# A change to a kernel

A Trainium2 kernel in raw Bass. Each change is traced through the code before it is run; then its result is given, and at the end why.

## The inputs

The reference program's inputs, by name, type and shape:

~~~text
x: float32 [8, 512, 256]
cond_256: float32 [8, 64]
L0_cond_q_right: float32 [4, 64]
L0_cond_spectral_gate: float32 [1, 1, 1, 64]
L0_ffn_W_in: float32 [256, 256]
L0_ffn_b_in: float32 [256]
L0_ffn_W_gate: float32 [256, 8]
L0_ffn_b_gate: float32 [8]
L0_ffn_W1: float32 [8, 256, 1024]
L0_ffn_b1: float32 [8, 1024]
L0_ffn_W2: float32 [8, 1024, 256]
L0_ffn_b2: float32 [8, 256]
L0_ffn_W_out: float32 [256, 256]
L0_ffn_b_out: float32 [256]
~~~

## The kernel

This version passes the check below. Parts that the changes do not touch are left out, as marked.

~~~python
import concourse.bass as bass
from concourse import mybir
from contextlib import ExitStack
def moe_program(nc, x, cond, q_right, gate, W_in, b_in, W_gate, b_gate, W1, b1, W2, b2, W_out, b_out, out):
    f32, f16, bf16, i32 = mybir.dt.float32, mybir.dt.float16, mybir.dt.bfloat16, mybir.dt.int32
    ALU, ACT, AX = mybir.AluOpType, mybir.ActivationFunctionType, mybir.AxisListType
    P = 128
    N, D = x.shape
    E, _, F = W1.shape
    KD, KF = D // P, F // P
    NT = N // P
    K = 2
    TS = 256
    H = TS // P
    NTILE = (K * N + E * (TS - 1)) // TS
    NA = NTILE * H
    CH = D // 4
    NCOND = cond.shape[0]
    XG = 4
    NG = NT // XG
    NP = NT // 2
# ... lines 22 to 27 left out
    with ctx:
        def sb(name, shape, dt):
            return ctx.enter_context(nc.sbuf_tensor(name, shape, dt))
        def sem(name):
            return ctx.enter_context(nc.semaphore(name))
        bank = [ctx.enter_context(nc.psum_tensor(f"bank{i}", [P, 512], f32)) for i in range(8)]
        FB = [bank[i] for i in (0, 1, 6, 7)]
        XB = [bank[i] for i in (2, 3)]
        YB = [bank[i] for i in (4, 5)]
        LB = [bank[i] for i in (6, 7)]
        LASTB = [bank[i] for i in (4, 3)]
        TB = [bank[i] for i in (2, 3)]
        ZB = [bank[i] for i in (0, 1, 4, 5)]
        w1s = sb("w1s", [P, E, 2, KD, F], f16)
        w2s = sb("w2s", [P, E, 2, KF, D], f16)
        ident = sb("ident", [P, P], f32)
# ... lines 44 to 47 left out
        before = sb("before", [P, P], f16)
        mask = sb("mask", [P, CH], f32)
        iota_row = sb("iota_row", [P, P], f32)
# ... lines 51 to 58 left out
        qsrc = sb("qsrc", [P, 4 + NCOND + 1], f32)
        wgr = sb("wgr", [P, KD, E], f32)
        brow = sb("brow", [E * KF + KD, P], f32)
        bgr = sb("bgr", [1, E], f32)
# ... lines 63 to 72 stand in the diff
        bT = sb("bT", [P, E * KF + KD], f32)
        bg = sb("bg", [P, E], f32)
        front1 = w1s[:, 1:E].bitcast(f32).rearrange("p e l k f -> p (e l k f)")
        front2 = w2s[:, 1:E].bitcast(f32).rearrange("p e l k f -> p (e l k f)")
        def cut1(at, n, pattern, **sizes):
            return front1[:, at:at + n].rearrange(pattern, **sizes)
        def cut2(at, n, pattern, **sizes):
            return front2[:, at:at + n].rearrange(pattern, **sizes)
        xin = cut1(0, NT * D, "p (t d) -> p t d", t=NT)
        zst = cut1(8192, 4 * 2 * D, "p (s c) -> p s c", s=4).bitcast(f16).rearrange(
            "p s (t l d) -> p s t l d", t=2, l=2)
        rt, weff, wefft = (cut1(10240 + i * KD * D, KD * D, "p (k d) -> p k d", k=KD) for i in range(3))
        binrep = cut1(11776, KD * P, "p (k d) -> p k d", k=KD)
        winr = cut1(12032, KD * D, "p (k d) -> p k d", k=KD)
        b3f = front1[0:3, 12544:12544 + 3 * D].rearrange("p (q d) -> p q d", q=3)
        b3r = front1[0:3, 13312:13312 + 3 * D // 2].bitcast(bf16).rearrange("p (q d) -> p q d", q=3)
        bin3 = front1[0:3, 13696:13696 + D].bitcast(bf16)
        xt_sb = cut2(0, NT * D, "p (i t k c) -> p i t k c", t=2, k=KD, c=P)
        xt_t = cut2(0, NT * D, "p (t k c) -> p t k c", k=KD, c=P)
# ... lines 92 to 101 left out
        cnt = sb("cnt", [P, 8, E], f32)
# ... lines 103 to 105 left out
        pick = sb("pick", [P, E, E], f32)
        etmp = sb("etmp", [P, E, E], f32)
# ... lines 108 to 114 left out
        tile_e = sb("tile_e", [1, NTILE], i32)
        te = front2[0:1, 8192:8192 + 2 * NTILE * E].rearrange("p (s a e) -> p s a e", s=2, a=NTILE)
        zss = sb("zss", [P, NT // 2], f32)
        xmax = sb("xmax", [P, NG + 2], f32)
# ... lines 119 to 123 left out
        bss = sb("bss", [P, E + 2], f32)
        binsq = sb("binsq", [P, KD], f32)
# ... lines 126 to 135 left out
        hf = sb("hf", [P, 1 + E], f32)
        hbr = sb("hbr", [P, 3, E], f32)
# ... lines 138 to 140 left out
        b1p = sb("b1p", [P, E, KF], f32)
        b1sq = sb("b1sq", [P, E, KF], f32)
        zj = sb("zj", [P, 2 * D], bf16)
        RAW = KD * F
        region = sb("region", [P, (3 * KF + 2 * KD) * TS + 4 * H * D + 2 * RAW], f32)
        midf = region[:, 0:KF * TS].rearrange("p (b c) -> p b c", b=4)
        xs = region[:, KF * TS:(KF + 2 * KD) * TS].bitcast(f16).rearrange("p (s l k t) -> p s l k t", s=2, l=2, k=KD)
        xsr = region[:, KF * TS:(KF + 2 * KD) * TS].bitcast(f16).rearrange("p (s m t) -> p s m t", s=2, m=2 * KD)
        mids = region[:, (KF + 2 * KD) * TS:(3 * KF + 2 * KD) * TS].bitcast(f16).rearrange(
            "p (s l b c) -> p s l b c", s=2, l=2, b=4)
        RG = (3 * KF + 2 * KD) * TS
        gx = region[:, RG:RG + 2 * H * D].bitcast(f16).rearrange("p (s h d) -> p s h d", s=2, h=H)
# ... lines 153 to 158 stand in the diff
        CT = 2
        NS = NT // CT
        SF = CT * K * D
# ... lines 162 to 164 left out
        def pairs(i):
            at = fin1[:, i * SF:(i + 1) * SF] if i < NF1 else fin2[:, (i - NF1) * SF:(i - NF1 + 1) * SF]
            return at.rearrange("p (t k d) -> p t k d", t=CT, k=K)
# ... lines 168 to 171 left out
        xres = [region[:, RR:RR + XC * D], region[:, RR + XC * D:RR + 2 * XC * D],
                w1s[:, 0].bitcast(f32).rearrange("p l k f -> p (l k f)"),
                w2s[:, 0].bitcast(f32).rearrange("p l k f -> p (l k f)")]
        def residual(i):
# ... lines 176 to 183 stand in the diff
        s_dc = sem("dve_chain")
        s_rep = sem("bias_replicas_ready")
        s_b3 = sem("bias_pieces_ready")
        s_n2 = sem("norm_squares_ready")
        s_root = sem("norm_roots_ready")
        s_rt = sem("rotation_ready")
        s_btp = sem("biases_transposed")
        s_bt = sem("biases_copied")
        s_wep = sem("weff_product")
        s_we = sem("weff_copied")
        s_wgp = sem("gate_product")
        s_wg = sem("gate_copied")
# ... lines 196 to 208 left out
        s_te = sem("tile_ranks_ready")
# ... lines 210 to 216 left out
        s_bsq = sem("b1_squared")
        s_xmx, s_xm1 = sem("x_max_ready"), sem("x_max_transposed")
# ... lines 219 to 245 left out
        x_t = x.rearrange("(t p) d -> p t d", p=P)
# ... lines 247 to 249 left out
        def quarter(j, i):
            if i < 2:
                return raw1[:, i, :], w1s[:, j, 0, i, :], w1s[:, j, 1, i, :], s12[:, j, 0:1].bitcast(f32)
            k = slice((i - 2) * KF // 2, (i - 1) * KF // 2)
# ... lines 254 to 258 left out
        def tiles(eng, step):
            for a in range(GT):
                step(a, a % 2, 0, a)
            with eng.Fori(1, E - 1) as g:
                for t in range(GT):
                    step(g * GT + t, t % 2, g, t)
            for a in range((E - 1) * GT, NTILE):
                step(a, a % 2, a // GT, a % GT)
        def combine(step):
# ... lines 268 to 290 stand in the diff
                e = sp.value_load(order_i[0:1, j:j + 1], min_val=0, max_val=E - 1)
                if j:
                    sp.wait_ge(s_wl, 4 * j - 2)
                sp.dma_start(raw1[:], W1[bass.ds(e, 1)].rearrange("e (k p) f -> p (e k) f", p=P)).then_inc(s_w1, 16)
            def load_w2(j):
                e = sp.value_load(order_i[0:1, j:j + 1], min_val=0, max_val=E - 1)
                if j:
                    sp.wait_ge(s_wl, 4 * j)
                sp.dma_start(raw2[:], W2[bass.ds(e, 1)].rearrange("e (k p) f -> p (e k) f", p=P)).then_inc(s_w2, 16)
                sp.dma_start(b2b[:, j, :], b2[bass.ds(e, 1), :].rearrange("e d -> (e d)").partition_broadcast(P)
                             ).then_inc(s_w2, 16)
            def turn(a):
                sp.wait_ge(s_g[a % 2], 16 * H * ((a + 1) // 2))
                if a >= 2:
                    sp.wait_ge(s_mp, 4 * (a - 1))
                for h in range(H):
                    sp.dma_start(xsr[:, a % 2, :, h * P:(h + 1) * P], gx[:, a % 2, h, :], transpose=True
                                 ).then_inc(s_xd[a % 2], 16)
            def load_residual():
                sp.wait_ge(s_wl, 4 * E)
                sp.wait_ge(s_yp, N // TS + 1)
# ... lines 312 to 314 left out
            def store_z(i):
                sp.wait_ge(s_zlo, i + 1)
# ... lines 317 to 320 left out
            sp.wait_ge(s_ord, 1)
# ... lines 322 to 325 left out
            sp.wait_ge(s_f[H - 1], 16)
# ... lines 327 to 339 left out
            sp.wait_ge(s_sc[0], 16 * H * ((NTILE + 1) // 2))
            sp.wait_ge(s_sc[1], 16 * H * (NTILE // 2))
            for i in range(NS):
                sp.dma_start(pairs(i), y_t[:, i * CT:(i + 1) * CT]).then_inc(s_yi[i], 16)
            sp.wait_ge(s_st, 16 * NS)
        @block.gpsimd
        def _(pool):
            chain = [0]
            def link(ins):
                chain[0] += 1
                ins.then_inc(s_pc, 1)
                pool.wait_ge(s_pc, chain[0])
# ... lines 352 to 363 stand in the diff
            g.tensor_copy(ident16[:], ident[:])
            g.memset(ones[:], 1.0)
            g.memset(ones16[:], 1.0)
            g.memset(ones3[:], 1.0)
            g.memset(wg[:], 0.0)
            g.iota(iota_row[:], [[1, P]], base=0, channel_multiplier=0, allow_small_or_imprecise_dtypes=True)
            g.iota(iota_e[:], [[1, E]], base=-E, channel_multiplier=0, allow_small_or_imprecise_dtypes=True)
            g.iota(t16[:], [[0, 2], [P, NT // 2]], base=1, channel_multiplier=1, allow_small_or_imprecise_dtypes=True)
            g.iota(iota16[:], [[1, P], [0, 2]], base=0, channel_multiplier=0, allow_small_or_imprecise_dtypes=True)
            g.iota(widx[:], [[1, K], [K * N // 2, 2]], base=0, channel_multiplier=0,
                   allow_small_or_imprecise_dtypes=True)
            g.iota(pad_row[:], [[P, NA]], base=K * N + 2, channel_multiplier=1,
# ... lines 376 to 381 stand in the diff
                hx = hf[:, 0:1]
                u, low, k2, k3, k4, k5 = (kk[:, i, j:j + 1] for i in range(6))
                link(g.tensor_copy(h12[:, j, :], hw[:, j, :]))
                link(g.tensor_scalar(u, h12[:, j, 0:1], hx, None, ALU.add))
                link(g.tensor_scalar(low, u, hbr[:, 1, j:j + 1], 0.0, ALU.subtract, ALU.max))
                link(g.tensor_scalar(k2, low, hbr[:, 2, j:j + 1], -1.0, ALU.subtract, ALU.mult))
                link(g.tensor_scalar(k3, h12[:, j, 0:1], k2, hzf[:, 1:2], ALU.add, ALU.add))
                link(g.tensor_scalar(k4, h12[:, j, 1:2], k2, 127.0 - 77.0, ALU.subtract, ALU.add))
                link(g.tensor_scalar(k5, k2, 127.0, None, ALU.add))
                link(g.tensor_scalar(cbits[:, :, 0, j:j + 1], kk[:, 3:6, j:j + 1], 1.0, 254.0, ALU.max, ALU.min))
                link(g.tensor_scalar(cbits[:, :, 1, j:j + 1], cbits[:, :, 0, j:j + 1], float(1 << 23), None,
                                     ALU.mult))
                g.tensor_tensor(b1p[:, j, :], bT[:, 0:E * KF].rearrange("p (e c) -> p e c", e=E)[
                    :, bass.ds(e, 1), :].rearrange("p e c -> p (e c)"),
                    cbits[:, 2, 1, j:j + 1].bitcast(f32).to_broadcast([P, KF]), ALU.mult).then_inc(s_tab, 1)
            def gather(a):
                for h in range(H):
                    at = src[:, 1, a * H + h:a * H + h + 1]
                    g.indirect_dma_start(out=gx[:, a % 2, h, :], out_offset=None, in_=zbuf,
                                         in_offset=bass.IndirectOffsetOnAxis(ap=at, axis=0)
                                         ).then_inc(s_g[a % 2] if a else s_f[h], 16)
            def scatter(a):
                for h in range(H):
                    pool.wait_ge(s_ys, a + 1 + h * (a == NTILE - 1))
                    at = dst[:, a * H + h:a * H + h + 1]
# ... lines 407 to 414 left out
            table(0)
            for a in range(NTILE):
                if a + 2 < NTILE:
# ... lines 418 to 422 left out
                if a % GT == 2 and a // GT + 1 < E:
                    table(a // GT + 1)
                if a:
                    scatter(a - 1)
            scatter(NTILE - 1)
            for i in range(NS):
                pool.wait_ge(s_o, i + 1)
                pool.dma_start(out_t[:, i * CT:(i + 1) * CT, :], residual(i)).then_inc(s_st, 16)
# ... lines 431 to 436 stand in the diff
                act.wait_ge(s_xtp, i + 1)
                s.activation(xt_sb[:, i].rearrange("p t k c -> p (t k c)"), TB[i % 2][:], ACT.Copy
                             ).then_inc(s_xt, 1)
            def exp(g):
                act.wait_ge(s_ml, g + 1)
                t = slice(g * LT, (g + 1) * LT)
                s.activation(ex[:, t], dl[:, t], ACT.Exp).then_inc(s_exp, 1)
# ... lines 444 to 470 left out
            for i in range(NP // 2):
                copy_xt(i)
# ... lines 473 to 483 stand in the diff
            z_out(0)
            exp(1)
            z_squares(0)
            for i in range(1, NP):
# ... lines 488 to 495 left out
            act.wait_ge(s_te, 1)
# ... lines 497 to 500 left out
            def tile(a, par, j):
                r = act.value_load(tile_e[0:1, a:a + 1], min_val=0, max_val=E - 1)
# ... lines 503 to 523 left out
            def copy_mix(i, par):
# ... lines 525 to 527 left out
                s.activation(zt[:, par].rearrange("p t k c -> p (t k c)"), bank[par][:], ACT.Copy).then_inc(s_zt, 1)
# ... lines 529 to 540 left out
        def _(dve):
            v = nc.vector
            chain = [0]
            def link(ins):
                chain[0] += 1
                ins.then_inc(s_dc, 1)
# ... lines 547 to 574 stand in the diff
            link(v.tensor_scalar(nrm[:, 6, :], nrm[:, 5, :], 0.5, None, ALU.mult))
# ... lines 576 to 604 stand in the diff
                link(v.tensor_scalar(hw[:, j], wn[:, j].bitcast(i32), 24, None, ALU.logical_shift_right))
                link(v.tensor_scalar(hk[:, j], hw[:, j], -1.0, 204.0, ALU.mult, ALU.add))
                v.tensor_scalar(s12[:, j], hk[:, j], 23, None, ALU.logical_shift_left).then_inc(s_s, 1)
                dve.wait_ge(s_s, j + 1)
            def piece(j, i):
# ... lines 610 to 636 stand in the diff
            def z_scale():
                dve.wait_ge(s_xm3, 1)
                v.tensor_copy(sqo[:, 1:1 + E], bank[5][:, 256:256 + E])
                link(v.tensor_scalar(zbd[:, 0:1], bank[5][:, 192:193], 2.0 * D, None, ALU.mult))
                link(v.tensor_tensor(zbd[:, 1:2], zbd[:, 0:1], bank[5][:, 257 + E:258 + E], ALU.mult))
                link(v.scalar_tensor_tensor(zbd[:, 2:3], bank[5][:, 256 + E:257 + E], 2.0, zbd[:, 1:2], ALU.mult,
# ... lines 643 to 647 left out
            def exponents():
                v.tensor_scalar(ho[:, 1:1 + E], sqo[:, 1:1 + E].bitcast(i32), 24, None, ALU.logical_shift_right)
                link(v.tensor_copy(hzf[:, 0:1], hz[:]))
                v.tensor_copy(hf[:, 1:1 + E], ho[:, 1:1 + E])
                v.tensor_scalar(hzf[:, 1:2], hzf[:, 0:1], 127.0 - 154.0, None, ALU.add)
                link(v.tensor_scalar(hzf[:, 2:3], hzf[:, 0:1], -77.0, None, ALU.add))
            def z_low(i):
                dve.wait_ge(s_zc, i + 1)
                for t in range(2):
                    last = v.scalar_tensor_tensor(zst[:, i % 4, t, 1, :], ZB[i % 4][:, t * D:(t + 1) * D],
                                                  sx[:, 0:1].bitcast(f32), zst[:, i % 4, t, 0, :], ALU.mult,
                                                  ALU.subtract)
                last.then_inc(s_zlo, 1)
            T3 = [P, LT, E]
            dve.wait_ge(s_wg, 1)
            for g in range(LG):
                t = slice(g * LT, (g + 1) * LT)
                ie = bc(iota_e[:].unsqueeze(1), T3)
                def wide(i):
                    return bc(mx[:, i, t].unsqueeze(2), T3)
                dve.wait_ge(s_lgt, g + 1)
                link(v.tensor_tensor(lg[:, t].rearrange("p (q b) e -> p q b e", q=LQ4),
                                     LB[g][:].rearrange("p (b q e) -> p q b e", b=LT // LQ4, q=LQ4)[:, :, :, 0:E],
                                     bc(bg[:].unsqueeze(1).unsqueeze(1), [P, LQ4, LT // LQ4, E]), ALU.add))
                link(v.tensor_reduce(mx[:, 0, t], lg[:, t], AX.X, ALU.max))
                v.tensor_tensor(dl[:, t], lg[:, t], wide(0), ALU.subtract).then_inc(s_ml, 1)
                dve.wait_ge(s_ml, g + 1)
                link(v.scalar_tensor_tensor(t3[:, t], dl[:, t], 0.0, ie, ALU.is_equal, ALU.mult))
# ... lines 676 to 682 stand in the diff
                link(v.tensor_tensor(t3[:, t], pr[:, t], wide(2), ALU.is_equal))
                link(v.tensor_tensor(t3[:, t], t3[:, t], ie, ALU.mult))
                link(v.tensor_reduce(mx[:, 1, t], t3[:, t], AX.X, ALU.min))
                link(v.tensor_tensor(oh[:, 1, t], ie, wide(1), ALU.is_equal))
# ... lines 687 to 692 stand in the diff
            E8 = [P, E, E]
            dve.wait_ge(s_rank, 1)
# ... lines 695 to 697 left out
            link(v.scalar_tensor_tensor(cnt[:, 0, :], incl[:, :, NT - 1], float(E), iota_e[:], ALU.mult, ALU.subtract))
            link(v.tensor_tensor(pre[:], bc(cnt[:, 0, :].unsqueeze(1), E8), bc(cnt[:, 0, :].unsqueeze(2), E8),
                                 ALU.is_gt))
            link(v.tensor_reduce(cnt[:, 1, :], pre[:], AX.X, ALU.add))
            link(v.tensor_tensor(pick[:], bc(iota_row[:, 0:E].unsqueeze(2), E8), bc(cnt[:, 1, :].unsqueeze(1), E8),
                                 ALU.is_equal))
            link(v.tensor_tensor(etmp[:], pick[:], bc(iota_row[:, 0:E].unsqueeze(1), E8), ALU.mult))
            link(v.tensor_reduce(cnt[:, 2, :], etmp[:], AX.X, ALU.add))
            v.tensor_copy(order_i[:], cnt[:, 2, :]).then_inc(s_ord, 1)
            z_low(2)
            v.tensor_tensor(sv[:], incl[:], rk[:, 0], ALU.add)
            link(v.tensor_scalar(cnti[:, 0, :], incl[:, :, NT - 1], float(TS - 1), None, ALU.add))
            link(v.tensor_scalar(cnti[:, 1, :], cnti[:, 0, :], TS.bit_length() - 1, None, ALU.logical_shift_right))
            link(v.tensor_copy(cnt[:, 3, :], cnti[:, 1, :]))
            link(v.tensor_tensor(etmp[:], pre[:], bc(cnt[:, 3, :].unsqueeze(1), E8), ALU.mult))
# ... lines 713 to 717 left out
            link(v.tensor_reduce(slot[:], ohs[:], AX.X, ALU.add))
# ... lines 719 to 722 left out
            for i in range(3, 6):
                z_low(i)
            NB = NT // 2
            for k in range(K):
# ... lines 727 to 729 left out
                v.tensor_tensor(ohb[:, k], bc(iota16[:].unsqueeze(1), [P, NB, P, 2]),
                                bc(u.unsqueeze(2), [P, NB, P, 2]), ALU.is_equal).then_inc(s_ohu, 1)
                z_low(6 + 3 * k)
                link(v.tensor_tensor(ohc[:], bc(iota16[:, 0:NA].unsqueeze(1), [P, NB, NA, 2]),
                                     bc(c.unsqueeze(2), [P, NB, NA, 2]), ALU.is_equal))
                z_low(7 + 3 * k)
# ... lines 736 to 754 stand in the diff
                                                                [P, 2 * K, NA]), ALU.is_gt, ALU.mult))
            link(v.tensor_reduce(ptmp[:], found.rearrange("p m c -> p c m"), AX.X, ALU.add))
            link(v.tensor_reduce(dsum[:], dhalf[:].rearrange("p m c -> p c m"), AX.X, ALU.add))
            link(v.scalar_tensor_tensor(dmap[:], ptmp[:], float(K), dsum[:], ALU.mult, ALU.add))
            link(v.scalar_tensor_tensor(ptmp[:], dmap[:], 0.0, pad_row[:], ALU.is_equal, ALU.mult))
            link(v.scalar_tensor_tensor(dst[:], dmap[:], -float(K), ptmp[:], ALU.add, ALU.add))
# ... lines 761 to 768 stand in the diff
            v.tensor_reduce(zmax[:, 0:1], zss[:], AX.X, ALU.max).then_inc(s_zn, 1)
            piece(0, 3)
            dve.wait_ge(s_zt1, 1)
            v.tensor_reduce(ztop[:], LB[0][0:1, 0:P], AX.X, ALU.max).then_inc(s_zt2, 1)
# ... lines 773 to 776 left out
            v.tensor_tensor(hf[:, 0:1], hzf[:, 3:4], hzf[:, 2:3], ALU.add).then_inc(s_ho, 1)
# ... lines 778 to 780 left out
            def y_out(a, par):
                r = dve.value_load(tile_e[0:1, a:a + 1], min_val=0, max_val=E - 1)
# ... lines 783 to 785 left out
                for h in range(H):
                    last = v.scalar_tensor_tensor(ysb[:, par, h, :], YB[par][:, h * D:(h + 1) * D],
# ... lines 788 to 790 left out
                last.then_inc(s_ys, 1)
            def tile(a, par, j):
                for b in range(4):
# ... lines 794 to 796 left out
                    v.tensor_tensor(mids[:, par, 1, b, :], midf[:, b, :], mids[:, par, 0, b, :],
                                    ALU.subtract).then_inc(s_mq, 1)
# ... lines 799 to 811 left out
            dve.wait_ge(s_te, 1)
# ... lines 813 to 823 left out
            dve.wait_ge(s_sc[0], NTILE // 2 * (16 * H))
            for h in range(H):
                dve.wait_ge(s_yp, NTILE + h)
# ... lines 827 to 830 left out
            def finish(i, par):
                dve.wait_ge(s_op, i + 1)
                dve.wait_ge(s_xb, i + 1)
                v.tensor_tensor(residual(i), bank[2 + par][:].rearrange("p (t d) -> p t d", t=CT), residual(i),
# ... lines 835 to 847 left out
            finish(NS - 1, 1)
        @block.tensor
# ... lines 850 to 858 stand in the diff
                if i >= 2:
                    pe.wait_ge(s_xt, i - 1)
                for t in range(2):
                    for k in range(KD):
                        last = tr(TB[i % 2][:, (t * KD + k) * P:(t * KD + k + 1) * P],
                                  xin[:, 2 * i + t, k * P:(k + 1) * P], ident[:])
                last.then_inc(s_xtp, 1)
            def logits_half(g):
                pe.wait_ge(s_xt, (g + 1) * NP // 2)
                for k in range(KD):
                    for q in range(LQ4):
                        t = g * LT + q * (LT // LQ4)
                        last = mm(LB[g][q * (P // LQ4):(q + 1) * (P // LQ4), :], wg[:, k, :],
                                  xt_t[:, t:t + LT // LQ4, k, :], start=(k == 0), stop=(k == KD - 1))
                last.then_inc(s_lgp, 1)
            def logits_t(g):
                pe.wait_ge(s_lgc, g + 1)
                for b in range(LT // LQ4):
                    last = tr(LB[g][:, b * P:(b + 1) * P], lgt[:, g, b * P:(b + 1) * P], ident[:])
                last.then_inc(s_lgt, 1)
            def z_pair(i):
                if i >= 4:
                    pe.wait_ge(s_zlo, i - 3)
                if i == 3:
                    pe.wait_ge(s_sx, 1)
                mm(ZB[i % 4][:], ones3[:], bin3[:], start=True, stop=False, skip_group_check=True)
                for t in range(2):
                    for k in range(KD):
                        last = mm(ZB[i % 4][:, t * D:(t + 1) * D], xt_sb[:, i, t, k, :], weff[:, k, :],
                                  start=False, stop=(k == KD - 1), skip_group_check=True)
                last.then_inc(s_zpr, 1)
            def rows_of_slots(k):
                pe.wait_ge(s_ohu, k + 1)
                pe.wait_ge(s_oh, k + 1)
                for t in range(NT):
                    half, i = divmod(t, NT // 2)
                    m = 2 * k + half
# ... lines 896 to 903 stand in the diff
                for kj in range(KD):
                    mm(bank[1][:, ki * D:(ki + 1) * D], rt[:, kj, ki * P:(ki + 1) * P], winr[:, kj, :],
                       start=(kj == 0), stop=(kj == KD - 1))
            for kd in range(KD):
                for kj in range(KD):
# ... lines 909 to 917 stand in the diff
                       start=(kd == 0), stop=(kd == KD - 1))
            pe.wait_ge(s_rep, 1)
# ... lines 920 to 926 stand in the diff
                pe.wait_ge(s_sq2, j + 1)
                mm(at, ones[:], wss[:], start=True, stop=True).then_inc(s_sp, 1)
# ... lines 929 to 949 stand in the diff
                    pe.wait_ge(s_m, LG)
                    m_et = m16[:].rearrange("p e t -> p (e t)")
# ... lines 952 to 960 left out
            tr(LB[0][0:1, 0:P], zmax[:, 0:1], ident[:]).then_inc(s_zt1, 1)
# ... lines 962 to 967 left out
            def first_layer(a, par, e, count, rank=None):
# ... lines 969 to 973 left out
                for b in range(4):
                    if later(a, 1):
                        pe.wait_ge(s_mf, a * 4 + (b - 3))
                    for c in range(2):
                        o = FB[b][:, c * TS:(c + 1) * TS]
                        for k in range(KD):
# ... lines 980 to 982 left out
                            last = mm(o, w1_at(e, 1, k, 2 * b + c), xs[:, par, 0, k, :], start=False,
                                      stop=(k == KD - 1))
                    last.then_inc(s_mp, 1)
                    if b == 1 and rank is not None:
                        norms(rank, XB[0][:, 0:2])
            def last_rows(e):
                pe.wait_ge(s_ys, NTILE - 2)
                pe.wait_ge(s_mq, NTILE * 4)
                for h in range(H):
                    for f in range(KF):
                        b, c = divmod(f, 2)
                        for l, w in ((0, 0), (1, 0), (0, 1)):
                            last = mm(LASTB[h][:, 0:D],
                                      mids[:, 0, l, b, c * TS + h * P:c * TS + (h + 1) * P], w2_at(e, w, f),
                                      start=(f == 0 and l == 0 and w == 0), stop=(f == KF - 1 and w == 1))
                    last.then_inc(s_yp, 1)
            def second_layer(a, par, e):
                if later(a, 2):
                    pe.wait_ge(s_ys, a - 1)
                for b in range(4):
                    pe.wait_ge(s_mq, a * 4 + (b + 1))
                    for c in range(2):
                        f = 2 * b + c
                        for l, w in ((0, 0), (1, 0), (0, 1)):
                            for h in range(H):
                                last = mm(YB[par][:, h * D:(h + 1) * D],
# ... lines 1009 to 1011 left out
                last.then_inc(s_yp, 1)
            def expert(a):
                return pe.value_load(tile_e[0:1, bass.ds(a, 1)], min_val=0, max_val=E - 1)
            def tile(a, par, g, t):
# ... lines 1016 to 1020 left out
                if later(a, 1):
                    last = expert(a - 1)
# ... lines 1023 to 1026 left out
            for h in range(H):
                pe.wait_ge(s_f[h], 16)
                for m in range(2 * KD):
                    at = m % KD * TS + h * P
                    last = tr(XB[m // KD][:].bitcast(f16)[:, at:at + P], gx[:, 0, h, m * P:(m + 1) * P], ident16[:])
            last.then_inc(s_r0p, 1)
            pe.wait_ge(s_te, 1)
            tiles(pe, tile)
            last_rows(expert(NTILE - 1))
            def project(i, par):
# ... lines 1037 to 1039 left out
                for t in range(CT):
                    for k in range(KD):
                        last = mm(bank[2 + par][:, t * D:(t + 1) * D], zt[:, par, t, k, :], wout[:, k, :],
                                  start=(k == 0), stop=(k == KD - 1))
                last.then_inc(s_op, 1)
            def mix_t(i, par):
                if i >= 2:
                    pe.wait_ge(s_zt, i - 1)
                for t in range(CT):
                    pe.wait_ge(s_z, i * CT + t + 1)
                    for k in range(KD):
                        last = tr(bank[par][:, (t * KD + k) * P:(t * KD + k + 1) * P],
                                  ztok[:, par, t, k * P:(k + 1) * P], ident[:])
                last.then_inc(s_zp, 1)
# ... lines 1054 to 1079 left out
~~~

## The check

Each version is built for the chip and then run in the instruction-level simulator with its race detector on. The run must end, and the outputs must be finite and agree with the reference within bounds. A version can fail by a data race, a semaphore race, a deadlock, NaN or inf, wrong values, a read of memory that it has not written, or a refusal by the build. The simulator fills memory that was never written with NaN and refuses most reads of bytes that still belong to an earlier tile.

## Change 1, to the kernel above

~~~diff
--- before.py
+++ after.py
@@ -63,10 +63,11 @@
         b2b = sb("b2b", [P, E, D], f32)
         boutb = sb("boutb", [P, D], f32)
         wout = sb("wout", [P, KD, D], f32)
-        lq = sb("lq", [P, 4, 4], f32)
+        sgn = sb("sgn", [P, 6, 4], f32)
+        lq = sb("lq", [P, 2, 4], f32)
         rq = sb("rq", [P, 4, 4], f32)
-        coef = sb("coef", [P, 4, 4], f32)
-        ctmp = sb("ctmp", [P, 4, 4], f32)
+        coef = sb("coef", [P, 2, 4], f32)
+        ctmp = sb("ctmp", [P, 2, 4, 4], f32)
         nrm = sb("nrm", [P, 8, 2], f32)
         qsq = sb("qsq", [P, 16], f32)
         wg = sb("wg", [P, KD, P // LQ4], f32)
@@ -153,6 +154,7 @@
         ysb = region[:, RG + 2 * H * D:RG + 4 * H * D].rearrange("p (s h d) -> p s h d", s=2, h=H)
         RR = RG + 4 * H * D
         raw1 = region[:, RR:RR + RAW].rearrange("p (k f) -> p k f", k=KD)
+        bpc = region[0:3, RR:RR + 2 * D].rearrange("p (s d) -> p s d", s=2)
         raw2 = region[:, RR + RAW:RR + 2 * RAW].rearrange("p (k d) -> p k d", k=KF)
         ohb = region[:, 0:K * P * NT // 2].bitcast(f16).rearrange("p (k b c q) -> p k b c q", k=K, c=P, q=2)
         oha = region[:, 4096:4096 + K * NA * NT // 2].bitcast(f16).rearrange("p (k b c q) -> p k b c q", k=K, c=NA, q=2)
@@ -176,8 +178,11 @@
             c, q = divmod(i, XC // CT)
             return xres[c][:, q * CT * D:(q + 1) * CT * D].rearrange("p (t d) -> p t d", t=CT)
         s_q, s_win, s_small, s_late = sem("q_loaded"), sem("win_loaded"), sem("small_loaded"), sem("late_loaded")
+        s_gt = sem("gate_loaded")
         s_x = [sem(f"x_loaded{i}") for i in range(NG)]
         s_w1, s_w2 = sem("w1_loaded"), sem("w2_loaded")
+        s_id = sem("identity_ready")
+        s_mask = sem("mask_ready")
         s_const = sem("constants_ready")
         s_pc = sem("pool_chain")
         s_lr = sem("quaternion_tables_ready")
@@ -268,23 +273,21 @@
             for i in range(NS):
                 step(i, i % 2)
         XB0 = 30
+        def load_channels(eng, half):
+            rows = slice(half * CH, (half + 1) * CH)
+            with nc.allow_non_contiguous_dma(reason="a few hundred words, one per channel"):
+                eng.dma_start(qsrc[rows, 4:4 + NCOND], cond.rearrange("c q -> q c")).then_inc(s_q, 16)
+                eng.dma_start(qsrc[rows, 0:4], q_right.rearrange("c q -> q c")).then_inc(s_q, 16)
+                eng.dma_start(qsrc[rows, 4 + NCOND:5 + NCOND], gate.rearrange("c q -> q c")).then_inc(s_gt, 16)
         @block.sync
         def _(sp):
-            for half in range(2):
-                rows = slice(half * CH, (half + 1) * CH)
-                with nc.allow_non_contiguous_dma(reason="a few hundred words, one per channel"):
-                    sp.dma_start(qsrc[rows, 0:4], q_right.rearrange("c q -> q c")).then_inc(s_q, 16)
-                    sp.dma_start(qsrc[rows, 4:4 + NCOND], cond.rearrange("c q -> q c")).then_inc(s_q, 16)
-                    sp.dma_start(qsrc[rows, 4 + NCOND:5 + NCOND], gate.rearrange("c q -> q c")).then_inc(s_q, 16)
+            load_channels(sp, 0)
             sp.dma_start(winr[:], W_in.rearrange("(k p) n -> p k n", p=P)).then_inc(s_win, 16)
             sp.dma_start(b3f[:, 0, :], b_in.partition_broadcast(3)).then_inc(s_win, 16)
-            sp.dma_start(xin[:, 0:XG], x_t[:, 0:XG, :]).then_inc(s_x[0], 16)
             sp.dma_start(wgr[:], W_gate.rearrange("(k p) n -> p k n", p=P)).then_inc(s_small, 16)
             sp.dma_start(brow[0:E * KF, :], b1.rearrange("e (c p) -> (e c) p", p=P)).then_inc(s_small, 16)
             sp.dma_start(brow[E * KF:E * KF + KD, :], b_in.rearrange("(k p) -> k p", p=P)).then_inc(s_small, 16)
             sp.dma_start(bgr[:], b_gate.rearrange("(a e) -> a e", a=1)).then_inc(s_small, 16)
-            for g in range(1, NG):
-                sp.dma_start(xin[:, g * XG:(g + 1) * XG], x_t[:, g * XG:(g + 1) * XG, :]).then_inc(s_x[g], 16)
             sp.dma_start(wout[:], W_out.rearrange("(k p) n -> p k n", p=P)).then_inc(s_late, 16)
             sp.dma_start(boutb[:], b_out.partition_broadcast(P)).then_inc(s_late, 16)
             def load_w1(j):
@@ -352,12 +355,13 @@
             g = nc.gpsimd
             link(g.memset(ident[:], 0.0))
             g.affine_select(out=ident[:], in_=ident[:], compare_op=ALU.not_equal, fill=1.0, base=0,
-                            pattern=[[-1, P]], channel_multiplier=1)
+                            pattern=[[-1, P]], channel_multiplier=1).then_inc(s_id, 1)
+            pool.wait_ge(s_id, 1)
             link(g.memset(mask[:], 0.0))
             link(g.affine_select(out=mask[:], in_=mask[:], compare_op=ALU.not_equal, fill=1.0, base=0,
                                  pattern=[[-1, CH]], channel_multiplier=1))
-            link(g.affine_select(out=mask[:], in_=mask[:], compare_op=ALU.not_equal, fill=1.0, base=-CH,
-                                 pattern=[[-1, CH]], channel_multiplier=1))
+            g.affine_select(out=mask[:], in_=mask[:], compare_op=ALU.not_equal, fill=1.0, base=-CH,
+                            pattern=[[-1, CH]], channel_multiplier=1).then_inc(s_mask, 1)
             link(g.memset(before[:], -1.0))
             link(g.affine_select(out=before[:], in_=before[:], compare_op=ALU.is_ge, fill=0.0, base=0,
                                  pattern=[[-1, P]], channel_multiplier=1))
@@ -376,6 +380,17 @@
                    allow_small_or_imprecise_dtypes=True)
             link(g.memset(scan_keep[:], 1.0))
             g.memset(scan_keep[:, :, 0:1], 0.0).then_inc(s_const, 1)
+            pool.wait_ge(s_win, 16 * 2)
+            for q in range(3):
+                link(g.tensor_copy(b3r[:, q, :], b3f[:, q, :]))
+                if q < 2:
+                    link(g.tensor_tensor(b3f[:, q + 1, :], b3f[:, q, :], b3r[:, q, :], ALU.subtract))
+            link(g.tensor_scalar(bpc[:, 0, :], b3r[:, 0, :], ident[0:3, 0:1], None, ALU.mult))
+            for q in range(1, 3):
+                link(g.tensor_scalar(bpc[:, 1, :], b3r[:, q, :], ident[0:3, q:q + 1], None, ALU.mult))
+                link(g.tensor_tensor(bpc[:, 0, :], bpc[:, 0, :], bpc[:, 1, :], ALU.add))
+            g.tensor_copy(bin3[:, 0:D], bpc[:, 0, :])
+            g.tensor_copy(bin3[:, D:2 * D], bpc[:, 0, :]).then_inc(s_b3, 1)
             def table(j):
                 e = pool.value_load(order_i[0:1, j:j + 1], min_val=0, max_val=E - 1)
                 pool.wait_ge(s_s, j + 1)
@@ -431,6 +446,9 @@
         @block.scalar
         def _(act):
             s = nc.scalar
+            load_channels(act, 1)
+            for g in range(NG):
+                act.dma_start(xin[:, g * XG:(g + 1) * XG], x_t[:, g * XG:(g + 1) * XG, :]).then_inc(s_x[g], 16)
             act.wait_ge(s_n2, 1)
             s.activation(nrm[:, 1, :], nrm[:, 0, :], ACT.Sqrt).then_inc(s_root, 1)
             def copy_xt(i):
@@ -473,11 +491,12 @@
             copy_logits(0)
             for i in range(NP // 2, NP):
                 copy_xt(i)
+                if i == 12:
+                    exp(0)
                 if i == 9:
                     act.wait_ge(s_we, 1)
                     s.activation(zj[:], weff.rearrange("p k d -> p (k d)"), ACT.Square,
                                  accum_out=bss[:, E + 1:E + 2]).then_inc(s_wsq, 1)
-            exp(0)
             copy_logits(1)
             act.wait_ge(s_sx, 1)
             act.wait_ge(s_wsq, 1)
@@ -547,28 +566,50 @@
                 dve.wait_ge(s_dc, chain[0])
             def bc(ap, shape):
                 return ap.to_broadcast(shape)
-            dve.wait_ge(s_q, 16 * 6)
+            link(v.memset(sgn[:], 1.0))
+            flat = sgn[:].rearrange("p r m -> p (r m)")
+            for at, n in ((1, 3), (7, 1), (9, 1), (14, 1)):
+                v.memset(flat[:, at:at + n], -1.0)
+            for rows, at, n in ((slice(0, CH), 17, 3), (slice(0, CH), 23, 1), (slice(CH, P), 18, 1),
+                                (slice(CH, P), 21, 1)):
+                last = v.memset(flat[rows, at:at + n], -1.0)
+            link(last)
+            dve.wait_ge(s_q, 16 * 4)
+            def row(first, rows, r):
+                t = qsrc[rows, first:first + 4].rearrange("p (c d) -> p c d", d=2)
+                return t[:, ::(-1 if r & 2 else 1), ::(-1 if r & 1 else 1)]
+            for half in range(2):
+                rows = slice(half * CH, (half + 1) * CH)
+                for k in range(2):
+                    v.tensor_copy(lq[rows, k, :].rearrange("p (c d) -> p c d", d=2), row(4, rows, 2 * k + half))
+            for j in range(4):
+                last = v.tensor_copy(rq[:, j, :].rearrange("p (c d) -> p c d", d=2), row(0, slice(0, P), j))
+            last.then_inc(s_lr, 1)
+            dve.wait_ge(s_lr, 1)
+            v.tensor_tensor(rq[:], rq[:], sgn[:, 0:4, :], ALU.mult)
+            link(v.tensor_tensor(lq[:], lq[:], sgn[:, 4:6, :], ALU.mult))
+            link(v.tensor_tensor(ctmp[:], bc(lq[:].unsqueeze(2), [P, 2, 4, 4]), bc(rq[:].unsqueeze(1), [P, 2, 4, 4]),
+                                 ALU.mult))
+            link(v.tensor_reduce(coef[:], ctmp[:], AX.X, ALU.add))
+            dve.wait_ge(s_mask, 1)
+            v.tensor_tensor(rt.rearrange("p k (i c) -> p (k i) c", i=4), bc(mask[:].unsqueeze(1), [P, 8, CH]),
+                            bc(coef[:].rearrange("p k i -> p (k i)").unsqueeze(2), [P, 8, CH]), ALU.mult
+                            ).then_inc(s_rt, 1)
             link(v.tensor_tensor(qsq[:, 0:4 + NCOND], qsrc[:, 0:4 + NCOND], qsrc[:, 0:4 + NCOND], ALU.mult))
             v.tensor_reduce(nrm[:, 2, 0:1], qsq[:, 0:4], AX.X, ALU.add)
             link(v.tensor_reduce(nrm[:, 2, 1:2], qsq[:, 4:4 + NCOND], AX.X, ALU.add))
             v.tensor_scalar(nrm[:, 0, :], nrm[:, 2, :], 1e-8, None, ALU.add).then_inc(s_n2, 1)
-            LQ = [[0, -1, -2, -3], [1, 0, -3, 2], [2, 3, 0, -1], [3, -2, 1, 0]]
-            RQ = [[0, 1, 2, 3], [-1, 0, -3, 2], [-2, 3, 0, -1], [-3, -2, 1, 0]]
-            for table, first, signs in ((lq, 4, LQ), (rq, 0, RQ)):
-                for i in range(4):
-                    for j in range(4):
-                        q = signs[i][j]
-                        last = v.tensor_scalar(table[:, i, j:j + 1], qsrc[:, first + abs(q):first + abs(q) + 1],
-                                               -1.0 if q < 0 else 1.0, None, ALU.mult)
-            last.then_inc(s_lr, 1)
-            dve.wait_ge(s_lr, 1)
-            for m in range(4):
-                to = coef if m == 0 else ctmp
-                link(v.tensor_tensor(to[:], bc(lq[:, :, m:m + 1], [P, 4, 4]), bc(rq[:, m:m + 1, :], [P, 4, 4]),
-                                     ALU.mult))
-                if m:
-                    link(v.tensor_tensor(coef[:], coef[:], ctmp[:], ALU.add))
+            def x_max(g):
+                dve.wait_ge(s_x[g], 16)
+                v.tensor_reduce(xmax[:, g:g + 1], xin[:, g * XG:(g + 1) * XG].rearrange("p t d -> p (t d)"), AX.X,
+                                ALU.max, apply_absolute_value=True).then_inc(s_xmx, 1)
+            x_max(0)
+            dve.wait_ge(s_btp, 1)
+            v.tensor_copy(bT[:], bank[7][:, 0:E * KF + KD]).then_inc(s_bt, 1)
+            dve.wait_ge(s_bt, 1)
+            v.tensor_copy(binrep[:], bc(bT[:, E * KF:E * KF + KD].unsqueeze(2), [P, KD, P])).then_inc(s_rep, 1)
             dve.wait_ge(s_root, 1)
+            dve.wait_ge(s_gt, 16 * 2)
             link(v.reciprocal(nrm[:, 3, :], nrm[:, 1, :]))
             link(v.tensor_tensor(nrm[:, 4, :], nrm[:, 3, :], nrm[:, 0, :], ALU.mult))
             link(v.tensor_tensor(nrm[:, 5, :], nrm[:, 4, :], nrm[:, 1, :], ALU.add))
@@ -576,29 +617,22 @@
             link(v.reciprocal(nrm[:, 7, :], nrm[:, 6, :]))
             link(v.tensor_tensor(qsq[:, 12:13], nrm[:, 7, 0:1], nrm[:, 7, 1:2], ALU.mult))
             link(v.tensor_tensor(qsq[:, 13:14], qsq[:, 12:13], qsrc[:, 4 + NCOND:5 + NCOND], ALU.mult))
-            link(v.tensor_scalar(coef[:], coef[:], qsq[:, 13:14], None, ALU.mult))
-            dve.wait_ge(s_const, 1)
-            for half in range(2):
-                rows = slice(half * CH, (half + 1) * CH)
-                for k in range(KD):
-                    last = v.tensor_tensor(rt[rows, k, :].rearrange("p (i c) -> p i c", i=4),
-                                           bc(mask[rows, :].unsqueeze(1), [CH, 4, CH]),
-                                           bc(coef[rows, 2 * k + half, :].unsqueeze(2), [CH, 4, CH]), ALU.mult)
-            last.then_inc(s_rt, 1)
-            dve.wait_ge(s_btp, 1)
-            v.tensor_copy(bT[:], bank[7][:, 0:E * KF + KD]).then_inc(s_bt, 1)
-            dve.wait_ge(s_bt, 1)
-            v.tensor_copy(binrep[:], bc(bT[:, E * KF:E * KF + KD].unsqueeze(2), [P, KD, P])).then_inc(s_rep, 1)
-            dve.wait_ge(s_win, 16 * 2)
-            for q in range(3):
-                link(v.tensor_copy(b3r[:, q, :], b3f[:, q, :]))
-                if q < 2:
-                    link(v.tensor_tensor(b3f[:, q + 1, :], b3f[:, q, :], b3r[:, q, :], ALU.subtract))
-            link(v.tensor_scalar(bin3[:, 0:D], b3r[:, 0, :], ident[0:3, 0:1], None, ALU.mult))
-            for q in range(1, 3):
-                link(v.scalar_tensor_tensor(bin3[:, 0:D], b3r[:, q, :], ident[0:3, q:q + 1], bin3[:, 0:D], ALU.mult,
-                                            ALU.add))
-            v.tensor_copy(bin3[:, D:2 * D], bin3[:, 0:D]).then_inc(s_b3, 1)
+            link(v.tensor_tensor(b1sq[:].rearrange("p e c -> p (e c)"), bT[:, 0:E * KF], bT[:, 0:E * KF], ALU.mult))
+            link(v.tensor_tensor(binsq[:], bT[:, E * KF:E * KF + KD], bT[:, E * KF:E * KF + KD], ALU.mult))
+            v.tensor_reduce(bss[:, E:E + 1], binsq[:], AX.X, ALU.add)
+            v.tensor_reduce(bss[:, 0:E], b1sq[:], AX.X, ALU.add).then_inc(s_bsq, 1)
+            x_max(1)
+            dve.wait_ge(s_wep, 1)
+            v.tensor_copy(wefft.rearrange("p k d -> p (k d)"), bank[6][:])
+            v.tensor_scalar(weff.rearrange("p k d -> p (k d)"), bank[1][:], qsq[:, 13:14], None, ALU.mult
+                            ).then_inc(s_we, 1)
+            x_max(2)
+            dve.wait_ge(s_wgp, 1)
+            v.tensor_scalar(wg[:, :, 0:E], bank[7][:, 128:128 + KD * E].rearrange("p (k e) -> p k e", k=KD),
+                            qsq[:, 13:14], None, ALU.mult)
+            v.tensor_copy(bg[:], bank[7][:, 192:192 + E]).then_inc(s_wg, 1)
+            for g in range(3, 6):
+                x_max(g)
             def powers(j, at):
                 dve.wait_ge(s_sp, j + 1)
                 link(v.tensor_copy(wn[:, j], at))
@@ -610,27 +644,6 @@
                 raw, high, low, scale = quarter(j, i)
                 dve.wait_ge(s_wh, 4 * j + i + 1)
                 v.scalar_tensor_tensor(low, raw, scale, high, ALU.mult, ALU.subtract).then_inc(s_wl, 1)
-            link(v.tensor_tensor(b1sq[:].rearrange("p e c -> p (e c)"), bT[:, 0:E * KF], bT[:, 0:E * KF], ALU.mult))
-            link(v.tensor_tensor(binsq[:], bT[:, E * KF:E * KF + KD], bT[:, E * KF:E * KF + KD], ALU.mult))
-            v.tensor_reduce(bss[:, E:E + 1], binsq[:], AX.X, ALU.add)
-            v.tensor_reduce(bss[:, 0:E], b1sq[:], AX.X, ALU.add).then_inc(s_bsq, 1)
-            def x_max(g):
-                dve.wait_ge(s_x[g], 16)
-                v.tensor_reduce(xmax[:, g:g + 1], xin[:, g * XG:(g + 1) * XG].rearrange("p t d -> p (t d)"), AX.X,
-                                ALU.max, apply_absolute_value=True).then_inc(s_xmx, 1)
-            for g in range(2):
-                x_max(g)
-            dve.wait_ge(s_wep, 1)
-            v.tensor_copy(weff.rearrange("p k d -> p (k d)"), bank[1][:])
-            v.tensor_copy(wefft.rearrange("p k d -> p (k d)"), bank[6][:]).then_inc(s_we, 1)
-            dve.wait_ge(s_wgp, 1)
-            v.tensor_copy(wg[:, :, 0:E], bank[7][:, 128:128 + KD * E].rearrange("p (k e) -> p k e", k=KD))
-            v.tensor_copy(bg[:], bank[7][:, 192:192 + E]).then_inc(s_wg, 1)
-            for g in range(2, NG):
-                x_max(g)
-            dve.wait_ge(s_xmx, NG)
-            link(v.tensor_reduce(xmax[:, NG:NG + 1], xmax[:, 0:NG], AX.X, ALU.max))
-            v.tensor_tensor(xmax[:, NG + 1:NG + 2], xmax[:, NG:NG + 1], xmax[:, NG:NG + 1], ALU.mult).then_inc(s_xmx, 1)
             def x_top():
                 dve.wait_ge(s_xm1, 1)
                 v.tensor_reduce(xtop[:], bank[5][0:1, 0:P], AX.X, ALU.max).then_inc(s_xm2, 1)
@@ -676,7 +689,12 @@
                 link(v.tensor_reduce(mx[:, 1, t], t3[:, t], AX.X, ALU.min))
                 link(v.tensor_tensor(oh[:, 0, t], ie, wide(1), ALU.is_equal))
                 if g == 0:
-                    x_top()
+                    for i in range(6, NG):
+                        x_max(i)
+                    dve.wait_ge(s_xmx, NG)
+                    link(v.tensor_reduce(xmax[:, NG:NG + 1], xmax[:, 0:NG], AX.X, ALU.max))
+                    v.tensor_tensor(xmax[:, NG + 1:NG + 2], xmax[:, NG:NG + 1], xmax[:, NG:NG + 1], ALU.mult
+                                    ).then_inc(s_xmx, 1)
                 dve.wait_ge(s_exp, g + 1)
                 link(v.scalar_tensor_tensor(pr[:, t], oh[:, 0, t], -2.0, ex[:, t], ALU.mult, ALU.add))
                 link(v.tensor_reduce(mx[:, 2, t], pr[:, t], AX.X, ALU.max))
@@ -687,6 +705,7 @@
                 v.tensor_tensor(m16[:, :, t].rearrange("p e t -> p t e"), oh[:, 0, t], oh[:, 1, t], ALU.add
                                 ).then_inc(s_m, 1)
                 if g == 0:
+                    x_top()
                     z_scale()
             for i in range(2):
                 z_low(i)
@@ -736,19 +755,8 @@
                 v.tensor_tensor(oha[:, k], ohc[:], bc(tt.unsqueeze(2), [P, NB, NA, 2]), ALU.mult).then_inc(s_oh, 1)
                 z_low(8 + 3 * k)
                 dve.wait_ge(s_oh, k + 1)
-            link(v.tensor_tensor(cnt[:, 6, :], cnt[:, 4, :], cnt[:, 3, :], ALU.add))
-            link(v.tensor_tensor(te[:, 0], bc(iota_row[0:1, 0:NTILE].unsqueeze(2), [1, NTILE, E]),
-                                 bc(cnt[0:1, 6, :].unsqueeze(1), [1, NTILE, E]), ALU.is_ge))
-            link(v.tensor_reduce(te[:, 1, :, 0], te[:, 0], AX.X, ALU.add))
-            v.tensor_scalar(tile_e[:], te[:, 1, :, 0], float(E - 1), None, ALU.min).then_inc(s_te, 1)
-            exponents()
-            link(v.tensor_tensor(etmp[:], pick[:], bc(hf[:, 1:1 + E].unsqueeze(1), E8), ALU.mult))
-            link(v.tensor_reduce(hbr[:, 0, :], etmp[:], AX.X, ALU.add))
-            v.tensor_scalar(hbr[:, 1, :], hbr[:, 0, :], 62.0, None, ALU.add)
-            link(v.tensor_scalar(hbr[:, 2, :], hbr[:, 0, :], -1.0, 76.0, ALU.mult, ALU.add))
             z_low(12)
             powers(0, TB[1][:, 0:2])
-            z_low(13)
             dve.wait_ge(s_ohp, K)
             found = bank[7][:, 0:2 * K * NA].rearrange("p (m c) -> p m c", m=2 * K)
             link(v.scalar_tensor_tensor(dhalf[:], found, 0.0, bc(widx[:].rearrange("p k h -> p (k h)").unsqueeze(2),
@@ -761,8 +769,19 @@
             link(v.tensor_scalar(src[:, 0, :], dmap[:], -float(K), 0.0, ALU.add, ALU.max))
             v.tensor_scalar(src[:, 1, :], src[:, 0, :], K.bit_length() - 1, None,
                             ALU.logical_shift_right).then_inc(s_idx, 1)
+            z_low(13)
             z_low(14)
             z_low(15)
+            link(v.tensor_tensor(cnt[:, 6, :], cnt[:, 4, :], cnt[:, 3, :], ALU.add))
+            link(v.tensor_tensor(te[:, 0], bc(iota_row[0:1, 0:NTILE].unsqueeze(2), [1, NTILE, E]),
+                                 bc(cnt[0:1, 6, :].unsqueeze(1), [1, NTILE, E]), ALU.is_ge))
+            link(v.tensor_reduce(te[:, 1, :, 0], te[:, 0], AX.X, ALU.add))
+            v.tensor_scalar(tile_e[:], te[:, 1, :, 0], float(E - 1), None, ALU.min).then_inc(s_te, 1)
+            exponents()
+            link(v.tensor_tensor(etmp[:], pick[:], bc(hf[:, 1:1 + E].unsqueeze(1), E8), ALU.mult))
+            link(v.tensor_reduce(hbr[:, 0, :], etmp[:], AX.X, ALU.add))
+            v.tensor_scalar(hbr[:, 1, :], hbr[:, 0, :], 62.0, None, ALU.add)
+            link(v.tensor_scalar(hbr[:, 2, :], hbr[:, 0, :], -1.0, 76.0, ALU.mult, ALU.add))
             for i in range(3):
                 piece(0, i)
             dve.wait_ge(s_zsq, NP)
@@ -850,9 +869,7 @@
         def _(pe):
             mm, tr = nc.tensor.matmul, nc.tensor.transpose
             NR = E * KF + KD
-            pe.wait_ge(s_const, 1)
-            pe.wait_ge(s_small, 16 * 4)
-            tr(bank[7][:, 0:NR], brow[:], ident[0:NR, 0:NR]).then_inc(s_btp, 1)
+            pe.wait_ge(s_id, 1)
             def x_pair(i):
                 g = 2 * i // XG
                 pe.wait_ge(s_x[g], 16)
@@ -896,8 +913,10 @@
                     last = mm(bank[7][:, m * NA:(m + 1) * NA], ohb[:, k, t // 2, :, t % 2],
                               oha[:, k, t // 2, :, t % 2], start=(i == 0), stop=(i == NT // 2 - 1))
                 last.then_inc(s_ohp, 1)
-            for i in range(4):
+            for i in range(2):
                 x_pair(i)
+            pe.wait_ge(s_small, 16 * 4)
+            tr(bank[7][:, 0:NR], brow[:], ident[0:NR, 0:NR]).then_inc(s_btp, 1)
             pe.wait_ge(s_rt, 1)
             pe.wait_ge(s_win, 16 * 2)
             for ki in range(KD):
@@ -909,9 +928,10 @@
                     last = mm(bank[6][:, kd * D:(kd + 1) * D], winr[:, kj, kd * P:(kd + 1) * P], rt[:, kj, :],
                               start=(kj == 0), stop=(kj == KD - 1))
             last.then_inc(s_wep, 1)
-            for i in range(4, 6):
+            for i in range(2, 5):
                 x_pair(i)
             pe.wait_ge(s_we, 1)
+            pe.wait_ge(s_const, 1)
             for ki in range(KD):
                 for kd in range(KD):
                     mm(bank[7][:, 128 + ki * E:128 + (ki + 1) * E], wefft[:, kd, ki * P:(ki + 1) * P], wgr[:, kd, :],
@@ -920,7 +940,7 @@
             for kd in range(KD):
                 mm(bank[7][:, 192:192 + E], binrep[:, kd, :], wgr[:, kd, :], start=(kd == 0), stop=False)
             mm(bank[7][:, 192:192 + E], ones[0:1, :], bgr[:], start=False, stop=True).then_inc(s_wgp, 1)
-            for i in range(6, 8):
+            for i in range(5, 8):
                 x_pair(i)
             def norms(j, at):
                 pe.wait_ge(s_sq1, j + 1)
@@ -929,21 +949,21 @@
             pe.wait_ge(s_wg, 1)
             pe.wait_ge(s_b3, 1)
             logits_half(0)
-            for i in range(8, 12):
+            for i in range(8, 10):
                 x_pair(i)
             logits_t(0)
-            for i in range(12, NP):
+            for i in range(10, NP):
                 x_pair(i)
+            logits_half(1)
             pe.wait_ge(s_xmx, NG + 1)
             tr(bank[5][0:1, 0:P], xmax[:, NG + 1:NG + 2], ident[:]).then_inc(s_xm1, 1)
-            logits_half(1)
+            z_pair(0)
+            logits_t(1)
             pe.wait_ge(s_xm2, 1)
             pe.wait_ge(s_bsq, 1)
             pe.wait_ge(s_wsq, 1)
             mm(bank[5][:, 256:256 + E + 2], ones[:], bss[:], start=True, stop=True)
             mm(bank[5][:, 192:193], ones[0:1, :], xtop[:], start=True, stop=True).then_inc(s_xm3, 1)
-            z_pair(0)
-            logits_t(1)
             for i in range(1, NP):
                 z_pair(i)
                 if i == 2:
~~~

### Trace

1. The diff, in order:
 - Buffers: `sgn` [P,6,4] is new. `lq` and `coef` shrink to [P,2,4], and `ctmp` grows to [P,2,4,4]. `bpc` aliases `region[0:3, RR:RR+2D]`, over `raw1`.
 - Semaphores: `s_gt`, `s_id` and `s_mask` are new.
 - Loads: channel half 0 goes to the sync queue, half 1 and the x loads go to the scalar queue, and the gate words count on `s_gt`.
 - Pool: `ident` increments `s_id`, `mask` increments `s_mask`, and the `b3r`/`bin3` pieces move here.
 - Scalar: `exp(0)` moves to after `copy_xt(12)`.
 - Vector: sign tables are rebuilt, the `qsq` scale moves from `coef` to `weff`/`wg`, the x maxima are spread out, and `te`, `exponents` and `hbr` move after `s_idx`.
 - Tensor: `s_id` comes first, `s_const` later. `x_pair`, `logits_half(1)`, `z_pair(0)` and `logits_t(1)` are reordered.

2. Sizes. `KD` = 2, since bank 1 holds `KD*D` = 512 words, so D = 256 and CH = 64. `b=4` with `c` = 2·TS gives KF = 8. `xin` ends at 8192, so NT = 32, NG = 8, NP = 16. SBUF grows by 96 − 32 − 32 + 64 = 96 bytes per partition.

3. Channel loads. Each half puts two increments of 16 on `s_q`, so the full total is 64, matching `dve.wait_ge(s_q, 16 * 4)`. `s_gt` totals 32, matching `16 * 2`. The Trainium skill's DMA page says only the full count means data landed; both waits take the full count. Rows 0–63 and 64–127 cover all partitions. Each x group has its own `s_x[g]`.

4. Are the signs right? The old `RQ[m][j]` uses component m xor j. `row(...)` reverses `c` for bit 2 and `d` for bit 1, giving element m xor r. Column signs of `RQ`: j=0 + − − − (flat 1–3), j=1 + + + − (7), j=2 + − + + (9), j=3 + + − + (14). `LQ` for half 0: i=0 is 17–19, i=2 is 23. For half 1: i=1 is 18, i=3 is 21. All match the memsets. These sets are disjoint per partition and follow a linked memset, and `link(last)` waits on the last of them in a strict FIFO queue. The reversed slices are reads with negative steps, −2 along `c` and −1 along `d`; the vector engine page names step ±1 only as a condition of a perf mode. Whether the slicing accepts negative steps is not printed, which leaves a small risk.

5. `coef[p,k,i]` sums `lq[p,k,m]*rq[p,i,m]`, with `lq` row k standing for the old row 2k+half on each half: the same product as before. `rt` as [P,8,64] equals the old two-half write, since (k i) flattens k·256 + i·64. `mask` is guarded by `s_mask`.

6. Is moving the scale legitimate? `bank[1]` row m is output index ki·128+m, whose channel is m mod 64; `rt` is diagonal in the channel. `qsq[m,13]` holds that channel's scale, because both halves load the same channels. So scaling `weff` per output partition is the same. `wefft` has the channel along its free axis and stays unscaled; the product `bank[7][:, 128...]` has it on partitions again, and `wg` is multiplied by `qsq[:, 13:14]`. `bg` never involved `rt`. Values agree apart from rounding.

7. Removed `dve.wait_ge(s_const, 1)`: which vector reads of pool constants remain? `iota_e` is first read after `dve.wait_ge(s_wg, 1)`, and `wg` is written after `dve.wait_ge(s_wgp, 1)`. The tensor engine reaches `s_wgp` only past `pe.wait_ge(s_const, 1)`. That also orders the pool's `g.memset(wg[:], 0.0)` before the partial write of `wg`, and `ones` before its matmul. `ident` in the early transposes is covered by `pe.wait_ge(s_id, 1)`.

8. Pool pieces. `pool.wait_ge(s_win, 16 * 2)` covers `b3f`; the in-place chain is linked at each step. `bpc[:, 1]` is rewritten at q=2 only after the linked add of q=1. Each partition keeps one nonzero bf16 piece, so the final cast is exact. All operands are SBUF, legal for this engine. Could `raw1`'s first load overwrite `bpc`? The sync queue waits `s_ord`, which descends from `s_lgt`, from `logits_half(0)`, which stands after `pe.wait_ge(s_b3, 1)`. `s_b3` fires on the last copy reading `bpc`. RR = 7168 + 2048 = 9216, beyond `ohb` and `oha`, if E is 8 as the shapes suggest.

9. PSUM bank 7. Transposed biases go to 0:NR, and the vector copy increments `s_bt`. The tensor engine next writes bank 7 after `s_we`, later in the vector queue than that copy, so `start=True` there meets no live read. Banks 1 and 6 are read before `s_we`; bank 6 is rewritten after `s_wg`, bank 1 by `z_pair(1)` later still.

10. Deadlock around the first half. `x_pair(9)` needs `s_xt` ≥ 8, given by copies 0–7, which precede `copy_logits(0)`. `logits_t(0)` then follows. `copy_xt(12)` needs `x_pair(12)`, which needs `s_xt` ≥ 11: available. `exp(0)` needs `s_ml` ≥ 1, from `s_lgt` ≥ 1, issued before `x_pair(10)`. The vector engine then runs `x_max(6)` and `x_max(7)`, which need only `s_x`, making `s_xmx` 8 and then 9, and waits `s_exp` ≥ 1. Copies 13–15 follow, so `logits_half(1)` sees 16.

11. Second half. The bank 5 transpose needs `s_xmx` = 9: already given. `x_top` now stands after `s_m`, and waits `s_xm1`, which is issued. `z_pair(0)` writes bank 0 without a wait on the vector engine. `logits_t(1)` needs `copy_logits(1)`, which stands before `act.wait_ge(s_sx, 1)`. Then `s_xm2` releases the bank 5 matmuls, and `s_xm3` releases `z_scale`. No cycle. The bank 5 rewrite follows `s_xm2`, and `z_pair(3)` keeps `s_sx`.

12. The vector tail. `s_ohp` is now awaited before `z_low(13)`. `z_pair(15)` needs only `s_zlo` ≥ 12, met by `z_low(11)`, so the tensor engine is not held by `z_low(13)`. The scalar `s_te` wait sits after its z loop; that loop's middle is left out, but later `z_low` calls need `s_zc` from that z loop, which the context places before `act.wait_ge(s_te, 1)`.

13. Does `table(0)` read `hbr` too early? `powers(0)` increments `s_s` before `hbr` is now written, and `table` itself waits only `s_s`. However, `hx = hf[:, 0:1]` was already written after `s_s` in the passing code, together with `s_ho`; a wait for it must stand in the unprinted lines before `table(0)`. `hbr` precedes that `s_ho` increment on the vector queue, so the same wait covers it. `te` lies in expert 5's `w2s`, and the vector engine itself fills it before any `piece`; the scalar writes of expert 5's weights there stand behind `s_te`.

14. Weighing. No printed line leaves a race, cycle, unwritten read or altered value. The riskiest new access is `bpc` over `raw1`, closed by `pe.wait_ge(s_b3, 1)` ahead of the logits that lead to `s_ord`. What remains is the acceptance of reversed slices and the unprinted pool waits. The forecast is a pass.

Verdict before the run: it passes the check (chance of passing: 83 in 100).

### Result

The version passed the check. It also gave the right result on a Trainium2 chip.

## Why change 1 passed

A near version failed with a data race:

~~~text
RaceCondition: Serialization hazard (Pool instruction with Q7 core 4 writing SBUF partitions 64-79 then Pool instruction with Q7 core 0 writing SBUF partitions 64-79): the earlier instruction is Pool instruction #12 and engine Pool is only synchronized with Pool instructions through #8 when the current instruction issues; two Q7 cores both reading, or both writing, the same 16 SBUF partitions at the same time can corrupt data and hang the Pool engine (seen on trn2 hardware). Make the Pool engine wait for the earlier instruction's completion before it issues the current one.
Earlier instruction:
[cut]
~~~

From that version to this one:

~~~diff
--- before.py
+++ after.py
@@ -183,5 +183,4 @@
         s_w1, s_w2 = sem("w1_loaded"), sem("w2_loaded")
         s_id = sem("identity_ready")
-        s_sg = sem("signs_ready")
         s_mask = sem("mask_ready")
         s_const = sem("constants_ready")
@@ -359,12 +358,4 @@
                             pattern=[[-1, P]], channel_multiplier=1).then_inc(s_id, 1)
             pool.wait_ge(s_id, 1)
-            link(g.memset(sgn[:], 1.0))
-            flat = sgn[:].rearrange("p r m -> p (r m)")
-            for at, n in ((1, 3), (7, 1), (9, 1), (14, 1)):
-                g.memset(flat[:, at:at + n], -1.0)
-            for rows, at, n in ((slice(0, CH), 17, 3), (slice(0, CH), 23, 1), (slice(CH, P), 18, 1),
-                                (slice(CH, P), 21, 1)):
-                last = g.memset(flat[rows, at:at + n], -1.0)
-            last.then_inc(s_sg, 1)
             link(g.memset(mask[:], 0.0))
             link(g.affine_select(out=mask[:], in_=mask[:], compare_op=ALU.not_equal, fill=1.0, base=0,
@@ -576,4 +567,12 @@
             def bc(ap, shape):
                 return ap.to_broadcast(shape)
+            link(v.memset(sgn[:], 1.0))
+            flat = sgn[:].rearrange("p r m -> p (r m)")
+            for at, n in ((1, 3), (7, 1), (9, 1), (14, 1)):
+                v.memset(flat[:, at:at + n], -1.0)
+            for rows, at, n in ((slice(0, CH), 17, 3), (slice(0, CH), 23, 1), (slice(CH, P), 18, 1),
+                                (slice(CH, P), 21, 1)):
+                last = v.memset(flat[rows, at:at + n], -1.0)
+            link(last)
             dve.wait_ge(s_q, 16 * 4)
             def row(first, rows, r):
@@ -588,5 +587,4 @@
             last.then_inc(s_lr, 1)
             dve.wait_ge(s_lr, 1)
-            dve.wait_ge(s_sg, 1)
             v.tensor_tensor(rq[:], rq[:], sgn[:, 0:4, :], ALU.mult)
             link(v.tensor_tensor(lq[:], lq[:], sgn[:, 4:6, :], ALU.mult))
~~~

The easiest place to break was the sign table, because its memsets start at two different partitions. The `v.memset(flat[:, at:at + n], -1.0)` writes over all rows begin at partition 0, while those on `slice(CH, P)` begin at 64. Here they run on the Vector engine: `last = v.memset(flat[rows, at:at + n], -1.0)`, closed by `link(last)`. That engine has no Q7 cores to drift apart; the Trainium skill gives it a strict FIFO queue and 128 lanes in lockstep.

The near version issued the same memsets as `g.memset`, with only the first linked. Pool counts its cores from the operand's start partition. An all-row memset has core 4 writing partitions 64-79, and the `slice(CH, P)` memset has core 0 writing them. The message says Pool was synchronized only through #8 when #12 was still the earlier instruction. Likely #8 is the linked memset and #12 the all-row one at column 14; the message does not quote them. The columns differ, but the message's rule goes by partitions and cores. Moving the writes removed the Pool pair and `s_sg`.

The new Pool arithmetic that remains keeps its operands on rows `0:3`, so core 0 does all of it.

The trace in hindsight. Step 4 decided the sign table, closing it with the linked memset, `link(last)` and the Vector FIFO. That holds, but it did not notice that the engine choice is what matters, and no step tested Pool operands for differing start partitions; step 8 checked only dependency, memory and the exactness of the cast. The risk named in step 14, `bpc` over `raw1`, is closed as stated. Recounted: 96 bytes of growth, `s_q` 64, `s_xmx` 9, RR 9216. The pass settles for this checker the reversed slices doubted in step 4, and that the left-out waits behind steps 12 and 13 suffice; the correct chip run supports it.

To carry over. When setup writes are placed on Pool, compare start partitions of unlinked instructions: an all-row write from 0 and a write from 64 give the same 16 partitions to different Q7 cores, even where the columns are disjoint.
